# A change to a kernel

A Trainium2 kernel in Tile. Each change is traced through the code before it is run; then its result is given, and at the end why.

## The inputs

The reference program's inputs, by name, type and shape:

~~~text
x: float32 [4, 1024, 512]
ctx_1024: float32 [4, 1024, 512]
L0_xattn_Wq: float32 [512, 512]
L0_xattn_Wk: float32 [512, 512]
L0_xattn_Wv: float32 [512, 512]
L0_xattn_bv: float32 [512]
L0_xattn_Wo: float32 [512, 512]
L0_xattn_bo: float32 [512]
L0_ffn_controller: float32 [512, 32, 4]
L0_ffn_f1: float32 [512, 32, 4, 32]
L0_ffn_bias: float32 [32, 4, 32]
L0_ffn_f2: float32 [32, 4, 32, 512]
~~~

## The kernel

This version passes the check below. Parts that the changes do not touch are left out, as marked.

~~~python
import math
from collections import deque
from contextlib import ExitStack
import concourse.bass as bass
import concourse.tile as tile
from concourse import mybir
from concourse.bass import ds, ts
from concourse.masks import make_identity
from concourse._compat import with_exitstack
F32 = mybir.dt.float32
BF16 = mybir.dt.bfloat16
AF = mybir.ActivationFunctionType
ALU = mybir.AluOpType
AX = mybir.AxisListType
PSUM = bass.MemoryType.PSUM
P = 128
EPS = 1e-5
NEG = -3.0e38
def layernorm_stats(nc, pool, x, n, eps_exp):
    stats = pool.tile([P, n, 6], F32, tag="ln_stats", name="ln_stats")
    mv = pool.tile([P, n, 2], F32, tag="ln_mv", name="ln_mv")
    rstd = pool.tile([P, n], F32, tag="ln_rstd", name="ln_rstd")
    for i in range(n):
        nc.vector.bn_stats(stats[:, i, :], x[:, i, :])
        nc.vector.bn_aggr(mv[:, i, :], stats[:, i, :])
    nc.vector.tensor_scalar_add(rstd, mv[:, :, 1], EPS)
# ... lines 27 to 33 stand in the diff
    HD = 32
    NC = D // P
# ... lines 36 to 59 stand in the diff
        nc.sync.dma_start(w, src.rearrange("(c p) n -> p c n", p=P))
        weights[key] = w
    cts, xnTs = {}, {}
    def load_ctx(b, half):
# ... lines 64 to 350 stand in the diff
            return False
        now[0] += part[0]
# ... lines 353 to 485 stand in the diff
    ident, _, mhalf = consts
    N, D = x2_dram.shape
    ES, F, T = 128, 32, 32
    G = N // T
    NT = N // P
    NC = D // P
    NQ = ES // 4
    GH = G // 2
    keep = ctx.enter_context(tc.tile_pool(name="ffn_keep", bufs=1))
    permT = keep.tile([ES, N], F32, tag="permT", name="permT")
    inner = keep.tile([P, NQ, G], F32, tag="inner", name="inner")
    bias_sb = keep.tile([P, NQ], F32, tag="bias", name="bias_sb")
    nc.sync.dma_start(bias_sb, biasT)
    with ExitStack() as first:
        rows = first.enter_context(tc.tile_pool(name="ffn_rows", bufs=1))
        xn = rows.tile([P, NT, D], F32, tag="xn2", name="xn2")
        perm = rows.tile([P, NT, ES], F32, tag="perm", name="perm")
        with ExitStack() as routing:
            rpool = routing.enter_context(tc.tile_pool(name="ffn_route", bufs=2))
            rw = routing.enter_context(tc.tile_pool(name="ffn_route_w", bufs=1))
            ps_x = routing.enter_context(tc.tile_pool(name="ps_x", bufs=3, space=PSUM))
            ps_l = routing.enter_context(tc.tile_pool(name="ps_l", bufs=2, space=PSUM))
            ctrl_sb = rw.tile([P, NC, ES], F32, tag="ctrl", name="ctrl_sb")
# ... lines 509 to 511 left out
            NB = 4
            for q in range(NT // NB):
                xt = rpool.tile([P, NB, D], F32, tag="xt", name=f"xt2_{q}")
                nc.sync.dma_start(
                    xt, x2_dram[ts(q, NB * P), :].rearrange("(t p) d -> p t d", p=P)
                )
                mv, rstd = layernorm_stats(nc, rpool, xt, NB, mhalf)
                xnT = rpool.tile([P, NC, NB * P], F32, tag="xnT", name=f"xnT2_{q}")
                for i in range(NB):
                    t = q * NB + i
                    nc.vector.tensor_scalar(
                        xn[:, t, :], xt[:, i, :], mv[:, i, 0:1], rstd[:, i : i + 1],
                        ALU.subtract, ALU.mult,
                    )
                    px = ps_x.tile([P, NC, P], F32, tag="px", name=f"px2_{t}")
                    for c in range(NC):
                        nc.tensor.transpose(px[:, c, :], xn[:, t, ts(c, P)], ident)
                    nc.scalar.copy(xnT[:, :, ts(i, P)], px)
                pl = ps_l.tile([ES, NB * P], F32, tag="pl", name=f"pl_{q}")
                for c in range(NC):
                    nc.tensor.matmul(
                        pl, lhsT=ctrl_sb[:, c, :], rhs=xnT[:, c, :],
                        start=(c == 0), stop=(c == NC - 1),
                    )
                ng = NB * P // T
                lg = rpool.tile([ES, ng, T], F32, tag="lg", name=f"lg_{q}")
                nc.vector.tensor_tensor(
                    lg, pl.rearrange("e (g t) -> e g t", t=T),
                    tie_sb.unsqueeze(1).to_broadcast([ES, ng, T]), ALU.add,
                )
                mx = rpool.tile([ES, ng], F32, tag="mx", name=f"mx_{q}")
                nc.vector.tensor_reduce(mx, lg, AX.X, ALU.max)
                nc.vector.tensor_tensor(
                    permT[:, ts(q, NB * P)].rearrange("e (g t) -> e g t", t=T), lg,
                    mx.unsqueeze(2).to_broadcast([ES, ng, T]), ALU.is_equal,
                )
                pp = ps_x.tile([P, NB, ES], F32, tag="px", name=f"pp_{q}")
                for i in range(NB):
                    nc.tensor.transpose(pp[:, i, :], permT[:, ts(q * NB + i, P)], ident)
                nc.scalar.copy(perm[:, ts(q, NB), :], pp)
        dpool = first.enter_context(tc.tile_pool(name="ffn_disp", bufs=2))
        f1pool = first.enter_context(tc.tile_pool(name="ffn_f1", bufs=6))
        ps_d = first.enter_context(tc.tile_pool(name="ps_d", bufs=4, space=PSUM))
        ps_i = first.enter_context(tc.tile_pool(name="ps_i", bufs=4, space=PSUM))
        TH = NT // 2
        QB = NQ // 4
        def load_f1(half, c, k):
            f1k = f1pool.tile([P, QB * P], F32, tag="f1", name=f"f1_{half}_{c}_{k}")
            nc.sync.dma_start(f1k, f1[ts(c, P), ts(k, QB * P)])
            return f1k
        def dispatch(half, c, disp, tb):
            disp_v = disp.rearrange("p e (r t) -> p r e t", r=4)
            pds = [
                ps_d.tile([P, 4, ES], F32, tag="pd", name=f"pd_{half}_{c}_{tb}_{r}")
                for r in range(4)
            ]
            for i in range(4):
                t = half * TH + tb * 4 + i
                for r in range(4):
                    nc.tensor.matmul(
                        pds[r][:, i, :],
                        lhsT=xn[ts(r, T), t, ts(c, P)],
                        rhs=perm[ts(r, T), t, :],
                        start=True, stop=True,
                    )
            for r in range(4):
                dst = disp_v[:, r, :, ts(tb, 4)]
# ... lines 579 to 581 left out
                else:
                    nc.scalar.copy(dst, src)
        def products(c, disp, f1k, pi, k):
            for q in range(QB):
                nq = k * QB + q
                for j in range(4):
                    nc.tensor.matmul(
                        pi[ts(j, F), q, :],
                        lhsT=f1k[:, ds((q * 4 + j) * F, F)],
                        rhs=disp[:, 16 * (nq // 4) + 4 * j + nq % 4, :],
                        start=(c == 0 and q == 0), stop=(c == NC - 1),
                        skip_group_check=True,
                    )
        def add_bias(half, pi, k):
            for q in range(QB):
                nq = k * QB + q
                nc.scalar.activation(
                    inner[:, nq, ts(half, GH)], pi[:, q, :], AF.Relu, bias=bias_sb[:, nq : nq + 1],
                )
        stages = [(half, c) for half in range(2) for c in range(NC)]
        before, pis = None, None
        order = {mybir.EngineType.PE, mybir.EngineType.DVE, mybir.EngineType.Activation}
        with tc.manual_schedule(engines=order):
            for half, c in stages + [(None, None)]:
                if c is not None:
                    disp = dpool.tile([P, ES, GH], F32, tag="disp", name=f"disp_{half}_{c}")
                if before and before[1] == 0:
                    pis = [
                        ps_i.tile([P, QB, GH], F32, tag="pi", name=f"pi_{before[0]}_{k}")
                        for k in range(4)
                    ]
                for k in range(4):
                    if c is not None:
                        dispatch(half, c, disp, k)
                    if before:
                        products(before[1], before[2], load_f1(before[0], before[1], k), pis[k], k)
                        if before[1] == NC - 1:
                            add_bias(before[0], pis[k], k)
                before = (half, c, disp)
    with ExitStack() as second:
# ... lines 622 to 629 stand in the diff
        x2_v = x2_dram.rearrange("(a t p) d -> a p t d", p=P, t=4)
        out_v = out.rearrange("(a t p) d -> a p t d", p=P, t=4)
        def evict(on_vector, dst, src):
            if on_vector:
                nc.vector.tensor_copy(dst, src)
            else:
                nc.scalar.copy(dst, src)
        def second_layer(dq, m, y):
            f2t = f2pool.tile([P, 4, DW], F32, tag="f2", name=f"f2_{dq}_{m}")
            nc.sync.dma_start(f2t, f2[dq, m])
            pys = [ps_y.tile([G, 4, DW], F32, tag="py", name=f"py_{dq}_{m}_{j}") for j in range(4)]
            for i in range(4):
                for j in range(4):
                    nc.tensor.matmul(
                        pys[j][:, i, :], lhsT=inner[ts(j, F), 4 * m + i, :],
                        rhs=f2t[ts(j, F), i, :], start=True, stop=True,
                    )
            for j in range(4):
                evict(
                    j == 0 or (j == 2 and dq == 0), y[:, :, ds(16 * m + 4 * j, 4)],
# ... lines 650 to 656 stand in the diff
        def combine(dq, a, yT):
            xt = xpool.tile([P, 4, DW], F32, tag="xr", name=f"xr_{dq}_{a}")
            nc.sync.dma_start(xt, x2_v[a, :, :, ts(dq, DW)])
            po = ps_o.tile([P, 4, DW], F32, tag="po", name=f"po2_{dq}_{a}")
            for i in range(4):
                t = 4 * a + i
                for r in range(4):
                    nc.tensor.matmul(
                        po[ts(r, T), i, :], lhsT=permT[:, ds(t * P + r * T, T)],
                        rhs=yT[:, (t // 16) * GH + r * 16 + t % 16, :], start=True, stop=True,
                    )
            nc.vector.tensor_tensor(xt, po, xt, ALU.add)
            nc.gpsimd.dma_start(out_v[a, :, :, ts(dq, DW)], xt)
        yT = None
        order = {mybir.EngineType.PE, mybir.EngineType.DVE, mybir.EngineType.Activation}
        with tc.manual_schedule(engines=order):
            for dq in range(DQ + 1):
                before = yT
                if dq < DQ:
                    y = ypool.tile([G, DW, ES], F32, tag="y", name=f"y_{dq}")
                for m in range(NM):
                    if dq < DQ:
                        second_layer(dq, m, y)
                    if dq:
                        combine(dq - 1, m, before)
                if dq < DQ:
                    yT = ypool.tile([ES, G, DW], F32, tag="yT", name=f"yT_{dq}")
                    for k in range(DW // 4):
                        turn(dq, k, y, yT)
@with_exitstack
def xattn_ffn(ctx: ExitStack, tc, x, ctxT, wqT, wkT, wvT, bv, woT, bo, ctrl, f1, biasT, f2, tie, out):
    nc = tc.nc
    B, S, D = x.shape
    N = B * S
    cpool = ctx.enter_context(tc.tile_pool(name="consts", bufs=1))
    dram = ctx.enter_context(tc.tile_pool(name="scratch", bufs=1, space=bass.MemoryType.DRAM))
    ident = cpool.tile([P, P], F32, tag="ident", name="ident")
    make_identity(nc, ident)
    ident16 = cpool.tile([P, P], BF16, tag="ident16", name="ident16")
    nc.vector.tensor_copy(ident16, ident)
    mhalf = cpool.tile([P, 4], F32, tag="mhalf", name="mhalf")
# ... lines 698 to 705 stand in the diff
    import concourse.bacc as bacc
    from concourse.bass_utils import run_bass_kernel_spmd
    a = {k.replace("L0_", ""): np.asarray(v) for k, v in inputs.items()}
    B, S, D = a["x"].shape
    tie = np.arange(32, dtype=np.float32) * (np.float32(1e-6) / np.float32(31))
    arrays = {
        "x": a["x"],
        "ctxT": a["ctx_1024"].transpose(0, 2, 1),
        "wqT": a["xattn_Wq"].T,
        "wkT": a["xattn_Wk"].T,
        "wvT": a["xattn_Wv"].T,
        "bv": a["xattn_bv"],
        "woT": a["xattn_Wo"].T,
        "bo": a["xattn_bo"],
        "ctrl": a["ffn_controller"].reshape(D, 8, 4, 4).transpose(0, 1, 3, 2).reshape(D, 128),
        "f1": a["ffn_f1"].reshape(D, 4096),
        "biasT": a["ffn_bias"].reshape(32, 128).T,
        "f2": a["ffn_f2"].reshape(8, 4, 128, 4, 128).transpose(3, 0, 2, 1, 4),
# ... lines 724 to 727 left out
    args = [
        nc.dram_tensor(k, v.shape, mybir.dt.from_np(v.dtype), kind="ExternalInput").ap()
        for k, v in arrays.items()
    ]
    out = nc.dram_tensor("out_dram", (B * S, D), F32, kind="ExternalOutput").ap()
# ... lines 733 to 735 left out
    return r.results[0]["out_dram"].reshape(B, S, D)
~~~

## The check

Each version is built for the chip and then run in the instruction-level simulator with its race detector on. The run must end, and the outputs must be finite and agree with the reference within bounds. A version can fail by a data race, a semaphore race, a deadlock, NaN or inf, wrong values, a read of memory that it has not written, or a refusal by the build. The simulator fills memory that was never written with NaN and refuses most reads of bytes that still belong to an earlier tile. Tile gives a tile its slot at its first write; tiles of one tag take their slots in the order in which the code first writes them, while other ready work may be reordered; a deadlock over slots is found when the kernel is built.

## Change 1, to the kernel above

~~~diff
--- before.py
+++ after.py
@@ -27,7 +27,7 @@
     nc.gpsimd.tensor_tensor(rstd, rstd, eps_exp[:, :n], ALU.pow)
     return mv, rstd
 @with_exitstack
-def attention_phase(ctx: ExitStack, tc, consts, x, ctxT, wqT, wkT, wvT, bv, woT, bo, x2_dram):
+def attention_phase(ctx: ExitStack, tc, consts, x, ctxT, wqT, wkT, wvT, bv, woT, bo, at_dram, x2_dram):
     nc = tc.nc
     ident, ident16, mhalf = consts
     B, D, S = ctxT.shape
@@ -36,24 +36,28 @@
     NT = S // P
     R = P // HD
     HS = 512
+    QS = 256
     scale = 1.0 / math.sqrt(HD)
     NU = B * NC
-    LARGE, SMALL, TURN = 0.86, 0.11, 0.09
-    now, dve, act, bank = [0.0], [0.0], [0.0], [0.0]
+    LARGE, SMALL = 0.86, 0.11
+    now, dve, act = [0.0], [0.0], [0.0]
+    bank = deque([0.0] * 2)
     def given(engine, cost):
         engine[0] = max(engine[0], now[0] + 0.2) + cost
         return engine[0]
     wpool = ctx.enter_context(tc.tile_pool(name="attn_w", bufs=1))
-    cpool = ctx.enter_context(tc.tile_pool(name="attn_ctx", bufs=3))
-    kvpool = ctx.enter_context(tc.tile_pool(name="attn_kv", bufs=3))
+    cpool = ctx.enter_context(tc.tile_pool(name="attn_ctx", bufs=2))
+    kvpool = ctx.enter_context(tc.tile_pool(name="attn_kv", bufs=2))
     qpool = ctx.enter_context(tc.tile_pool(name="attn_q", bufs=2))
-    ppool = ctx.enter_context(tc.tile_pool(name="attn_p", bufs=6))
-    apool = ctx.enter_context(tc.tile_pool(name="attn_acc", bufs=4))
+    ppool = ctx.enter_context(tc.tile_pool(name="attn_p", bufs=14))
+    apool = ctx.enter_context(tc.tile_pool(name="attn_acc", bufs=6))
+    mpool = ctx.enter_context(tc.tile_pool(name="attn_max", bufs=2))
     spool = ctx.enter_context(tc.tile_pool(name="attn_small", bufs=2))
     opool = ctx.enter_context(tc.tile_pool(name="attn_out", bufs=2))
-    ps_s = ctx.enter_context(tc.tile_pool(name="ps_s", bufs=3, space=PSUM))
+    ps_s = ctx.enter_context(tc.tile_pool(name="ps_s", bufs=2, space=PSUM))
     ps_av = ctx.enter_context(tc.tile_pool(name="ps_av", bufs=1, space=PSUM))
-    ps_m = ctx.enter_context(tc.tile_pool(name="ps_m", bufs=1, space=PSUM))
+    ps_c = ctx.enter_context(tc.tile_pool(name="ps_c", bufs=1, space=PSUM))
+    ps_m = ctx.enter_context(tc.tile_pool(name="ps_m", bufs=2, space=PSUM))
     weights = {}
     def load_weight(key, src):
         w = wpool.tile([P, NC, D], F32, tag=f"w_{key}", name=f"w_{key}")
@@ -64,287 +68,298 @@
         ct = cpool.tile([P, NC, HS], F32, tag="ct", name=f"ct_{b}_{half}")
         nc.sync.dma_start(ct, ctxT[b, :, ts(half, HS)].rearrange("(c p) t -> p c t", p=P))
         cts[b, half] = ct
-    def load_step(b, half):
-        load_ctx(b, half)
-        return
-        yield
-    x_t = x.rearrange("b (h t p) d -> b h p t d", p=P, t=4)
+    x_t = x.rearrange("b (h t p) d -> b h p t d", p=P, t=2)
     def ln_steps(b):
         held, ready = {}, {}
-        def load(half):
-            if half == 0:
-                xnTs[b] = qpool.tile([P, NC, S], F32, tag="xnT", name=f"xnT_{b}", bufs=1)
-            xt = qpool.tile([P, 4, D], F32, tag="xt", name=f"xt_{b}_{half}", bufs=1)
-            nc.sync.dma_start(xt, x_t[b, half])
-            held[half] = xt
+        def load(pair):
+            if pair < NT // 2:
+                xt = qpool.tile([P, 2, D], F32, tag="xt", name=f"xt_{b}_{pair}")
+                nc.sync.dma_start(xt, x_t[b, pair])
+                held[pair] = xt
         def center(t):
-            half, i = divmod(t, 4)
+            pair, i = divmod(t, 2)
             if i == 0:
-                held[half] = (held[half], *layernorm_stats(nc, spool, held[half], 4, mhalf))
-            xt, mv, rstd = held[half]
-            xn = qpool.tile([P, D], F32, tag="xn", name=f"xn_{b}_{t}")
+                held[pair] = (held[pair], *layernorm_stats(nc, spool, held[pair], 2, mhalf))
+            xt, mv, rstd = held[pair]
+            xn = xt[:, i, :]
             nc.vector.tensor_scalar(
-                xn, xt[:, i, :], mv[:, i, 0:1], rstd[:, i : i + 1], ALU.subtract, ALU.mult
+                xn, xn, mv[:, i, 0:1], rstd[:, i : i + 1], ALU.subtract, ALU.mult
             )
             ready[t] = xn
         def step(t):
-            if t % 4 < 3:
+            if t == 0:
+                xnTs[b] = qpool.tile([P, NC, S], F32, tag="xnT", name=f"xnT_{b}", bufs=1)
+            if t + 1 < NT:
                 center(t + 1)
+                given(dve, 1.0)
             xn = ready.pop(t)
             px = ps_m.tile([P, NC, P], F32, tag="pm", name=f"px_{b}_{t}")
             for c in range(NC):
                 nc.tensor.transpose(px[:, c, :], xn[:, ts(c, P)], ident)
             yield 4 * SMALL, act, 0.6
             nc.scalar.copy(xnTs[b][:, :, ts(t, P)], px)
+            if t % 2:
+                load(t // 2 + 2)
         return load, center, step
     ks, vs, qs = {}, {}, {}
-    def kq_steps(u):
+    def k_step(u, half):
         b, hc = divmod(u, NC)
-        def k_step(half):
-            if half == 0:
-                ks[u] = kvpool.tile([P, S], F32, tag="kT", name=f"kT_{u}")
-            pk = ps_m.tile([P, HS], F32, tag="pm", name=f"pk_{u}_{half}")
+        if half == 0:
+            ks[u] = kvpool.tile([P, S], F32, tag="kT", name=f"kT_{u}")
+        pk = ps_m.tile([P, HS], F32, tag="pm", name=f"pk_{u}_{half}")
+        for c in range(NC):
+            nc.tensor.matmul(
+                pk, lhsT=weights["k"][:, c, ts(hc, P)], rhs=cts[b, half][:, c, :],
+                start=(c == 0), stop=(c == NC - 1),
+            )
+            yield (LARGE,) if c < NC - 1 else (LARGE, act, 0.6)
+        nc.scalar.copy(ks[u][:, ts(half, HS)], pk)
+    def q_step(u, half):
+        b, hc = divmod(u, NC)
+        if half == 0:
+            qs[u] = kvpool.tile([P, S], F32, tag="qT", name=f"qT_{u}")
+        pq = ps_m.tile([P, HS], F32, tag="pm", name=f"pq_{u}_{half}")
+        for c in range(NC):
+            nc.tensor.matmul(
+                pq, lhsT=weights["q"][:, c, ts(hc, P)], rhs=xnTs[b][:, c, ts(half, HS)],
+                start=(c == 0), stop=(c == NC - 1),
+            )
+            yield (LARGE,) if c < NC - 1 else (LARGE, act, 0.6)
+        nc.scalar.activation(qs[u][:, ts(half, HS)], pq, AF.Copy, scale=scale)
+    def v_step(u, half):
+        b, hc = divmod(u, NC)
+        if half == 0:
+            vs[u] = kvpool.tile([P, NT, P], F32, tag="v", name=f"v_{u}")
+        pv = ps_m.tile([P, 4, P], F32, tag="pm", name=f"pv_{u}_{half}")
+        for t in range(4):
             for c in range(NC):
                 nc.tensor.matmul(
-                    pk, lhsT=weights["k"][:, c, ts(hc, P)], rhs=cts[b, half][:, c, :],
+                    pv[:, t, :], lhsT=cts[b, half][:, c, ts(t, P)],
+                    rhs=weights["v"][:, c, ts(hc, P)],
                     start=(c == 0), stop=(c == NC - 1),
                 )
-                yield (LARGE,) if c < NC - 1 else (LARGE, act, 0.6)
-            nc.scalar.copy(ks[u][:, ts(half, HS)], pk)
-        def q_step(half):
-            if half == 0:
-                qs[u] = kvpool.tile([P, S], F32, tag="qT", name=f"qT_{u}")
-            pq = ps_m.tile([P, HS], F32, tag="pm", name=f"pq_{u}_{half}")
-            for c in range(NC):
-                nc.tensor.matmul(
-                    pq, lhsT=weights["q"][:, c, ts(hc, P)], rhs=xnTs[b][:, c, ts(half, HS)],
-                    start=(c == 0), stop=(c == NC - 1),
-                )
-                yield (LARGE,) if c < NC - 1 else (LARGE, act, 0.6)
-            nc.scalar.activation(qs[u][:, ts(half, HS)], pq, AF.Copy, scale=scale)
-        return [q_step(0), q_step(1)], [k_step(0), k_step(1)]
-    def v_steps(u):
-        b, hc = divmod(u, NC)
-        def v_step(half):
-            if half == 0:
-                vs[u] = kvpool.tile([P, NT, P], F32, tag="v", name=f"v_{u}", bufs=2)
-            pv = ps_m.tile([P, 4, P], F32, tag="pm", name=f"pv_{u}_{half}")
-            for t in range(4):
-                for c in range(NC):
-                    nc.tensor.matmul(
-                        pv[:, t, :], lhsT=cts[b, half][:, c, ts(t, P)],
-                        rhs=weights["v"][:, c, ts(hc, P)],
-                        start=(c == 0), stop=(c == NC - 1),
-                    )
-                yield (LARGE,) if t < 3 else (LARGE, dve, 0.7)
-            nc.vector.tensor_tensor(
-                vs[u][:, ts(half, 4), :], pv,
-                bv_sb[:, ts(hc, P)].unsqueeze(1).to_broadcast([P, 4, P]), ALU.add,
-            )
-        return [v_step(0), v_step(1)]
-    atTs = {}
+            yield (LARGE,) if t < 3 else (LARGE, dve, 0.7)
+        nc.vector.tensor_tensor(
+            vs[u][:, ts(half, 4), :], pv,
+            bv_sb[:, ts(hc, P)].unsqueeze(1).to_broadcast([P, 4, P]), ALU.add,
+        )
     residuals = {}
-    def load_residual(b, t):
-        xt = opool.tile([P, D], F32, tag="xr", name=f"xr_{b}_{t}", bufs=3)
-        nc.sync.dma_start(xt, x[b, ts(t, P), :])
+    def load_rows(b, t):
+        if t < NT:
+            at = opool.tile([P, NC, P], F32, tag="atl", name=f"atl_{b}_{t}")
+            nc.sync.dma_start(at, at_dram[b][:, ts(t, P)].rearrange("(c p) q -> p c q", p=P))
+            xt = opool.tile([P, D], F32, tag="xr", name=f"xr_{b}_{t}", bufs=3)
+            nc.sync.dma_start(xt, x[b, ts(t, P), :])
+            residuals[b, t] = (at, xt)
+    def o_step(b, t, ahead=True):
+        if (b, t) not in residuals:
+            load_rows(b, t)
+        if ahead:
+            load_rows(b, t + 1)
+        at, xt = residuals.pop((b, t))
         nc.gpsimd.tensor_tensor(xt, xt, bo_sb, ALU.add)
-        residuals[b, t] = xt
-    def o_step(b, t, pool=ps_m, tag="pm", ahead=None):
-        if (b, t) not in residuals:
-            load_residual(b, t)
-        if ahead:
-            load_residual(*ahead)
-        po = pool.tile([P, D], F32, tag=tag, name=f"po_{b}_{t}")
+        po = ps_m.tile([P, D], F32, tag="pm", name=f"po_{b}_{t}")
         for c in range(NC):
             nc.tensor.matmul(
-                po, lhsT=atTs[b * NC + c][:, ts(t, P)], rhs=weights["o"][:, c, :],
+                po, lhsT=at[:, c, :], rhs=weights["o"][:, c, :],
                 start=(c == 0), stop=(c == NC - 1),
             )
             yield (LARGE,) if c < NC - 1 else (LARGE, dve, 0.7)
-        xt = residuals.pop((b, t))
         nc.vector.tensor_tensor(xt, po, xt, ALU.add)
-        nc.gpsimd.dma_start(x2_dram[ds(b * S + t * P, P), :], xt)
-    masks = []
-    for name, base in (("first", 0), ("strict", -1)):
-        m = wpool.tile([P, P], BF16, tag=f"mask_{name}", name=f"mask_{name}")
-        nc.gpsimd.memset(m, 0.0)
-        nc.gpsimd.affine_select(
-            out=m, in_=m, compare_op=ALU.is_ge, fill=NEG, base=base,
-            pattern=[[-(P + 2), P]], channel_multiplier=P + 1,
-        )
-        masks.append(m)
+        nc.sync.dma_start(x2_dram[ds(b * S + t * P, P), :], xt)
     ones16 = wpool.tile([P, P], BF16, tag="ones16", name="ones16")
     nc.gpsimd.memset(ones16, 1.0)
     pick = wpool.tile([P, 4, HD], F32, tag="pick", name="pick")
-    spread = wpool.tile([P, 4, P], F32, tag="spread", name="spread")
     nc.gpsimd.memset(pick, 0.0)
     for g in range(4):
         for m in range(g, HD, 4):
             nc.gpsimd.memset(pick[:, g, m : m + 1], 1.0)
-        nc.vector.tensor_copy(
-            spread[:, g, :].rearrange("p (r m) -> p r m", m=HD),
-            ident.rearrange("p (r m) -> p r m", m=HD)[:, :, g : g + 1].to_broadcast([P, R, HD]),
-        )
     mxs_tiles = []
     for n in range(2):
-        m = wpool.tile([P, 4, R, HD], BF16, tag=f"mxs{n}", name=f"mxs{n}")
+        m = wpool.tile([P, 2, R, HD], BF16, tag=f"mxs{n}", name=f"mxs{n}")
         nc.vector.memset(m, 0.0)
         mxs_tiles.append(m)
+    steps = [(u, qq, p) for u in range(NU) for qq in range(4) for p in range(qq + 1)]
+    NS = len(steps)
+    LAG = 6
+    banks, scores, mxs, sums, avs, raws, mbs, atTs = {}, {}, {}, {}, {}, {}, {}, {}
+    def width(s):
+        u, qq, p = steps[s]
+        return HS if p < qq else QS + P
+    def score(s):
+        u, qq, p = steps[s]
+        scs = [ps_s.tile([P, 2, HS], F32, tag="sc", name=f"sc_{s}_{g}") for g in range(2)]
+        for a in range(2):
+            n = min(QS, width(s) - a * QS)
+            for r in range(R):
+                rr = ds(r * HD, HD)
+                nc.tensor.matmul(
+                    scs[r // 2][:, r % 2, ds(a * QS, n)], lhsT=ks[u][rr, ts(2 * p + a, P)],
+                    rhs=qs[u][rr, ds((qq + 1) * QS - n, n)], start=True, stop=True,
+                )
+        banks[s] = scs
+        now[0] += 0.2 + 0.9 * width(s) / HS
+    def keep(s, g):
+        st = ppool.tile([P, 2, HS], F32, tag="st", name=f"st_{s}_{g}")
+        scores[s, g] = st
+        nc.scalar.copy(st[:, :, : width(s)], banks[s][g][:, :, : width(s)])
+        given(act, 0.1 + 2.0e-3 * width(s))
+    def mask(s, g):
+        u, qq, p = steps[s]
+        if p < qq:
+            return
+        st = scores[s, g].rearrange("p h (a q) -> p h a q", q=P)
+        parts = [(st[:, :, 0:3:2, :], -1)] if qq else [(st[:, :, 0:1, :], 0), (st[:, :, 2:3, :], -1)]
+        for d, base in parts:
+            nc.gpsimd.affine_select(
+                out=d, in_=d, compare_op=ALU.is_ge, fill=NEG, base=base,
+                pattern=[[0, 2], [0, d.shape[2]], [P + 1, P]], channel_multiplier=-(P + 2),
+            )
+    def gather(s, g, engine, tiles, pool, tag, op):
+        u, qq, p = steps[s]
+        st = scores[s, g]
+        first = p == 0
+        if first:
+            tiles[u, qq, g] = pool.tile([P, 2, QS], F32, tag=tag, name=f"{tag}_{u}_{qq}_{g}")
+        to = tiles[u, qq, g]
+        if p < qq:
+            if first:
+                engine.tensor_tensor(to, st[:, :, :QS], st[:, :, QS:], op)
+            else:
+                engine.tensor_tensor(to, to, st[:, :, :QS], op)
+                engine.tensor_tensor(to, to, st[:, :, QS:], op)
+        elif first:
+            engine.tensor_copy(to[:, :, :P], st[:, :, :P])
+            engine.tensor_tensor(to[:, :, P:], st[:, :, P:QS], st[:, :, QS : QS + P], op)
+        else:
+            engine.tensor_tensor(to, to, st[:, :, :QS], op)
+            engine.tensor_tensor(to[:, :, P:], to[:, :, P:], st[:, :, QS : QS + P], op)
+    def add_max(s, g):
+        gather(s, g, nc.vector, mxs, mpool, f"mx{g}", ALU.max)
+        given(dve, 0.2 + 2.0e-3 * width(s))
+    def add_sum(s, g):
+        gather(s, g, nc.gpsimd, sums, apool, "acc", ALU.add)
     nms, mxTs = {}, {}
-    pieces = [(i, c0, min(HS, (i + 1) * P - c0)) for i in range(NT) for c0 in range(0, (i + 1) * P, HS)]
-    def score_piece(u, k):
-        i, c0, n = pieces[k]
-        kT, qT = ks[u], qs[u]
-        half = i // 4
-        if (u, half) not in nms:
-            nms[u, half] = spool.tile([P, 2, 4, R], F32, tag=f"nm{half}", name=f"nm_{u}_{half}")
-        nm = nms[u, half]
-        scs = [
-            ps_s.tile([P, 2, HS], F32, tag="sc", name=f"sc_{u}_{k}_{g}") for g in range(2)
-        ]
-        diag = c0 + n == (i + 1) * P
+    def reduce_max(u, qq, i):
+        if i == 0:
+            nms[u, qq] = spool.tile([P, 2, R], F32, tag="nm", name=f"nm_{u}_{qq}")
+        pt = ps_c.tile([P, R, P], F32, tag="pc", name=f"pt_{u}_{qq}_{i}")
         for r in range(R):
-            rr = ds(r * HD, HD)
+            nc.tensor.transpose(pt[:, r, :], mxs[u, qq, r // 2][:, r % 2, ts(i, P)], ident)
+        now[0] += 4 * SMALL
+        nc.vector.tensor_reduce(nms[u, qq][:, i, :], pt, AX.X, ALU.max, negate=True)
+        given(dve, 0.65)
+    def split_max(u, qq):
+        n = nms.pop((u, qq))
+        rows = mxs_tiles[qq % 2]
+        nc.vector.tensor_copy(rows[:, :, :, 0], n)
+        rest = spool.tile([P, 2, R], F32, tag="rest", name=f"rest_{u}_{qq}")
+        nc.vector.tensor_tensor(rest, n, rows[:, :, :, 0], ALU.subtract)
+        nc.vector.tensor_copy(rows[:, :, :, 1], rest)
+        nc.vector.tensor_tensor(rest, rest, rows[:, :, :, 1], ALU.subtract)
+        nc.vector.tensor_copy(rows[:, :, :, 2], rest)
+        given(dve, 0.6)
+    def turn_max(u, qq):
+        rows = mxs_tiles[qq % 2]
+        pt = ps_c.tile([P, 2, P], BF16, tag="pc", name=f"pmx_{u}_{qq}")
+        for i in range(2):
+            nc.tensor.transpose(pt[:, i, :], rows[:, i].rearrange("p r m -> p (r m)"), ident16)
+        now[0] += 0.2
+        mxT = spool.tile([P, QS], BF16, tag="mxT", name=f"mxT_{u}_{qq}")
+        nc.vector.tensor_copy(mxT, pt.rearrange("p i q -> p (i q)"))
+        given(dve, 0.3)
+        mxTs[u, qq] = mxT
+    def spread_max(u, qq, g):
+        if g == 0:
+            mbs[u, qq] = mpool.tile([P, 2, 2, QS], F32, tag="mb", name=f"mb_{u}_{qq}")
+        pb = ps_c.tile([P, 2, QS], F32, tag="pc", name=f"pmb_{u}_{qq}_{g}")
+        for i in range(2):
+            rr = ds((2 * g + i) * HD, HD)
             nc.tensor.matmul(
-                scs[r // 2][:, r % 2, :n], lhsT=qT[rr, ts(i, P)], rhs=kT[rr, ds(c0, n)],
-                start=True, stop=not diag,
+                pb[:, i, :], lhsT=ones16[rr, :], rhs=mxTs[u, qq][rr, :], start=True, stop=True
             )
-        if diag:
+        now[0] += 0.25
+        nc.scalar.copy(mbs[u, qq][:, g], pb)
+        given(act, 0.6)
+    def subtract_max(s, g):
+        u, qq, p = steps[s]
+        st, mb = scores[s, g], mbs[u, qq][:, g]
+        if p < qq:
+            parts = [(st.rearrange("p h (a q) -> p h a q", q=QS), mb)]
+        else:
+            parts = [
+                (st[:, :, P : P + QS].rearrange("p h (a q) -> p h a q", q=P), mb[:, :, P:]),
+                (st[:, :, :P].unsqueeze(2), mb[:, :, :P]),
+            ]
+        for d, m in parts:
+            nc.vector.tensor_tensor(d, d, m.unsqueeze(2).to_broadcast(list(d.shape)), ALU.add)
+        given(dve, 0.1 + 2.0e-3 * width(s))
+    def exponent(s, g):
+        st = scores[s, g][:, :, : width(s)]
+        nc.scalar.activation(st, st, AF.Exp)
+        given(act, 0.1 + 2.0e-3 * width(s))
+    def weigh_values(s):
+        u, qq, p = steps[s]
+        if p == 0:
+            avs[u, qq] = ps_av.tile([P, QS], F32, tag="av", name=f"av_{u}_{qq}")
+        for a in range(2):
+            n = min(QS, width(s) - a * QS)
             for r in range(R):
+                rr = ds(r * HD, HD)
                 nc.tensor.matmul(
-                    scs[r // 2][:, r % 2, ds(n - P, P)], lhsT=ident16,
-                    rhs=masks[0 if i == 0 else 1], start=False, stop=True,
-                )
-        now[0] += LARGE * n / HS + TURN + (0.3 if diag else 0.0)
-        given(dve, 2 * (0.15 + 2.1e-3 * n))
+                    avs[u, qq][rr, QS - n :], lhsT=vs[u][:, 2 * p + a, rr],
+                    rhs=scores[s, r // 2][:, r % 2, ds(a * QS, n)],
+                    start=(p == 0 and a == 0), stop=(p == qq and a == 1),
+                )
+        now[0] += 0.25 + 0.9 * width(s) / HS
         for g in range(2):
-            nc.vector.tensor_reduce(
-                nm[:, c0 // HS, i % 4, ts(g, 2)], scs[g][:, :, :n], AX.X, ALU.max, negate=True
-            )
-    def split_maxima(u, half):
-        nm = nms.pop((u, half))
-        if half == 1:
-            nc.vector.tensor_tensor(nm[:, 0], nm[:, 0], nm[:, 1], ALU.min)
-        mxs = mxs_tiles[half]
-        n = nm[:, 0]
-        nc.vector.tensor_copy(mxs[:, :, :, 0], n)
-        rest = spool.tile([P, 4, R], F32, tag="rest", name=f"rest_{u}_{half}")
-        nc.vector.tensor_tensor(rest, n, mxs[:, :, :, 0], ALU.subtract)
-        nc.vector.tensor_copy(mxs[:, :, :, 1], rest)
-        nc.vector.tensor_tensor(rest, rest, mxs[:, :, :, 1], ALU.subtract)
-        nc.vector.tensor_copy(mxs[:, :, :, 2], rest)
-        given(dve, 1.0)
-        yield None
-        pt = ps_m.tile([P, 4, P], BF16, tag="pm", name=f"pmx_{u}_{half}")
-        for i in range(4):
-            nc.tensor.transpose(pt[:, i, :], mxs[:, i].rearrange("p r m -> p (r m)"), ident16)
-        yield 0.3, dve, 0.4
-        mxT = spool.tile([P, HS], BF16, tag=f"mxT{half}", name=f"mxT_{u}_{half}", bufs=1 + half)
-        nc.vector.tensor_copy(mxT, pt.rearrange("p i q -> p (i q)"))
-        mxTs[u, half] = mxT
-    blocks = [(h, j) for h in range(2) for j in range(4 * (h + 1))]
-    prs, accs, avs = {}, {}, {}
-    def first_query(h, j):
-        return max(0, j - 4 * h) * P
-    def key_block(u, k):
-        h, j = blocks[k]
-        kT, qT, mxT = ks[u], qs[u], mxTs[u, h]
-        q0 = first_query(h, j)
-        n = HS - q0
-        scs = [
-            ps_s.tile([P, 2, HS], F32, tag="sc", name=f"st_{u}_{k}_{g}") for g in range(2)
-        ]
-        for r in range(R):
-            rr = ds(r * HD, HD)
-            nc.tensor.matmul(
-                scs[r // 2][:, r % 2, :n], lhsT=kT[rr, ts(j, P)],
-                rhs=qT[rr, ds(h * HS + q0, n)], start=True, stop=False,
-            )
-        for r in range(R):
-            rr = ds(r * HD, HD)
-            nc.tensor.matmul(
-                scs[r // 2][:, r % 2, :n], lhsT=ones16[rr, :], rhs=mxT[rr, ds(q0, n)],
-                start=False, stop=True,
-            )
-        now[0] += (LARGE * 1.25) * n / HS + TURN
-        given(act, 2 * (0.2 + 1.8e-3 * n))
-        prs[u, k] = []
-        for g in range(2):
-            pr = ppool.tile([P, 2, HS], F32, tag="pr", name=f"pr_{u}_{k}_{g}")
-            nc.scalar.activation(pr[:, :, :n], scs[g][:, :, :n], AF.Exp)
-            if j >= 4 * h:
-                d = pr[:, :, :P]
-                nc.gpsimd.affine_select(
-                    out=d, in_=d, compare_op=ALU.is_ge, fill=0.0, base=0 if j == 0 else -1,
-                    pattern=[[0, 2], [P + 1, P]], channel_multiplier=-(P + 2),
-                )
-            prs[u, k].append(pr)
-    def add_sums(u, k, g, engine):
-        h, j = blocks[k]
-        q0 = first_query(h, j)
-        n = HS - q0
-        pr = prs[u, k][g]
-        if j == 1:
-            acc = apool.tile([P, 2, HS], F32, tag="acc", name=f"acc_{u}_{h}_{g}")
-            accs[u, h, g] = acc
-            before = prs[u, k - 1][g]
-            if q0:
-                engine.tensor_copy(acc[:, :, :q0], before[:, :, :q0])
-            engine.tensor_tensor(acc[:, :, q0:], before[:, :, q0:], pr[:, :, :n], ALU.add)
-        elif j > 1:
-            acc = accs[u, h, g][:, :, q0:]
-            engine.tensor_tensor(acc, acc, pr[:, :, :n], ALU.add)
-        if engine is nc.vector and j:
-            given(dve, 0.1 + 2.2e-3 * n)
-    def weigh_values(u, k):
-        h, j = blocks[k]
-        q0 = first_query(h, j)
-        last = 4 * (h + 1) - 1
-        if j == 0:
-            avs[u, h] = ps_av.tile([P, HS], F32, tag="av", name=f"av_{u}_{h}")
-        pr = prs[u, k]
-        for r in range(R):
-            rr = ds(r * HD, HD)
-            nc.tensor.matmul(
-                avs[u, h][rr, q0:], lhsT=vs[u][:, j, rr], rhs=pr[r // 2][:, r % 2, : HS - q0],
-                start=(j == 0), stop=(j == last),
-            )
-        now[0] += LARGE * (HS - q0) / HS + TURN
-        if j == last:
-            given(act, 0.6)
-            raw = opool.tile([P, HS], F32, tag="raw", name=f"raw_{u}_{h}", bufs=1)
-            nc.scalar.copy(raw, avs.pop((u, h)))
-            avs[u, h] = raw
-        if k:
-            prs.pop((u, k - 1), None)
-    def normalize(u, h):
+            scores.pop((s, g))
+        if p == qq:
+            h, i = divmod(qq, 2)
+            if i == 0:
+                raws[u, h] = opool.tile([P, HS], F32, tag="raw", name=f"raw_{u}_{h}", bufs=3)
+            nc.scalar.copy(raws[u, h][:, ts(i, QS)], avs.pop((u, qq)))
+            given(act, 0.4)
+    rds = {}
+    def denominators(u, h):
         pd = ps_m.tile([P, P], F32, tag="pm", name=f"pd_{u}_{h}")
         for g in range(4):
             for r in range(R):
                 nc.tensor.matmul(
                     pd[ds(r * HD, HD), :], lhsT=pick[:, g, :],
-                    rhs=accs[u, h, r // 2][:, r % 2, ts(g, P)],
+                    rhs=sums[u, 2 * h + g // 2, r // 2][:, r % 2, ts(g % 2, P)],
                     start=(g == 0), stop=(g == 3),
                 )
-        yield 0.9, dve, 1.0
+        now[0] += 0.9
         rd = spool.tile([P, P], F32, tag="rd", name=f"rd_{u}_{h}")
         nc.vector.reciprocal(rd, pd)
-        yield None
+        single_given(dve, 1.0)
+        rds[u, h] = rd
+    def normalize(u, h):
+        b, hc = divmod(u, NC)
+        rd = rds.pop((u, h))
         pb = ps_m.tile([P, 4, P], F32, tag="pm", name=f"pb_{u}_{h}")
         for g in range(4):
-            nc.tensor.matmul(pb[:, g, :], lhsT=spread[:, g, :], rhs=rd, start=True, stop=True)
-        yield 4 * 2 * SMALL, dve, 0.7
-        if h == 0:
-            atTs[u] = opool.tile([P, S], F32, tag="atT", name=f"atT_{u}", bufs=7)
-        nc.vector.tensor_tensor(
-            atTs[u][:, ts(h, HS)], avs.pop((u, h)), pb.rearrange("p g q -> p (g q)"), ALU.mult
-        )
-    fill, soon = deque(), deque()
+            for r in range(R):
+                rr = ds(r * HD, HD)
+                nc.tensor.matmul(
+                    pb[rr, g, :],
+                    lhsT=ident[rr, ds(r * HD + g, 1)].to_broadcast([HD, HD]),
+                    rhs=rd[rr, :], start=True, stop=True,
+                )
+        now[0] += 0.9
+        single_given(dve, 0.7)
+        raw = raws.pop((u, h))
+        nc.vector.tensor_tensor(raw, raw, pb.rearrange("p g q -> p (g q)"), ALU.mult)
+        nc.sync.dma_start(at_dram[b][ts(hc, P), ts(h, HS)], raw)
+    fill = deque()
     open_step, owed = [None], [0.0]
+    def single_given(engine, cost):
+        bank.append(given(engine, cost))
+        bank.popleft()
     def run(step):
         for part in step:
-            if part:
-                now[0] += part[0]
+            now[0] += part[0]
     def advance(step):
         part = next(step, None)
         if part is None:
@@ -353,133 +368,128 @@
         owed[0] -= part[0]
         if len(part) == 1:
             return True
-        bank[0] = given(part[1], part[2])
-        more = next(step, "end")
-        if more is None:
-            soon.append((now[0] + 1.5, step))
+        single_given(part[1], part[2])
+        next(step, None)
         return False
-    def choose(force):
-        for i in range(len(soon)):
-            if soon[i][0] <= now[0] or (force and not fill):
-                step = soon[i][1]
-                del soon[i]
-                return step
-        return fill.popleft() if fill else None
+    def one_part():
+        if open_step[0] is None:
+            if not fill:
+                return False
+            open_step[0] = fill.popleft()[1]
+        if not advance(open_step[0]):
+            open_step[0] = None
+        return True
     def slot(credit):
         owed[0] += credit
         while owed[0] > 0:
-            if open_step[0] is None:
-                if now[0] < bank[0]:
-                    return
-                open_step[0] = choose(False)
-                if open_step[0] is None:
-                    return
-            if not advance(open_step[0]):
-                open_step[0] = None
-    def one_part():
-        if open_step[0] is None:
-            open_step[0] = choose(True)
-        if not advance(open_step[0]):
-            open_step[0] = None
-    def begin(step, wait):
-        next(step)
-        soon.append((now[0] + wait, step))
+            if not one_part():
+                owed[0] = 0.0
     load_weight("q", wqT)
     ln_load, ln_center, ln_step = ln_steps(0)
     ln_load(0)
+    ln_load(1)
     ln_center(0)
     load_ctx(0, 0)
     load_weight("k", wkT)
-    for t in range(4):
+    for t in range(NT):
         run(ln_step(t))
-    ln_load(1)
-    ln_center(4)
-    load_ctx(0, 1)
-    load_weight("v", wvT)
-    bv_sb = wpool.tile([P, D], F32, tag="bv", name="bv_sb")
-    nc.sync.dma_start(bv_sb, bv.partition_broadcast(P))
-    bo_sb = wpool.tile([P, D], F32, tag="bo", name="bo_sb")
-    nc.sync.dma_start(bo_sb, bo.partition_broadcast(P))
-    load_weight("o", woT)
+        if t == 3:
+            load_ctx(0, 1)
+            load_weight("v", wvT)
+            bv_sb = wpool.tile([P, D], F32, tag="bv", name="bv_sb")
+            nc.sync.dma_start(bv_sb, bv.partition_broadcast(P))
+            bo_sb = wpool.tile([P, D], F32, tag="bo", name="bo_sb")
+            nc.sync.dma_start(bo_sb, bo.partition_broadcast(P))
+            load_weight("o", woT)
+    for half in range(2):
+        run(q_step(0, half))
+        run(k_step(0, half))
+    NSU = NS // NU
+    NEVER = NS + LAG
+    next_ln = None
+    def ended(s):
+        if 0 <= s < NS and steps[s][1] == steps[s][2]:
+            return steps[s][:2]
+    for s in range(NS + LAG + 2):
+        u, i = divmod(s, NSU)
+        if i == 0 and u < NU:
+            b, hc = divmod(u, NC)
+            begin = s + NSU
+            more = b < B - 1
+            todo = [(LAG, 4, v_step(0, half)) for half in range(2)] if u == 0 else []
+            if more and hc == 3:
+                for half in range(2):
+                    load_ctx(b + 1, half)
+                todo += [(NEVER, 0.5, next_ln[2](t)) for t in range(4, NT)]
+            if u + 1 < NU:
+                for half in range(2):
+                    todo.append((begin + 3 * half, 4, q_step(u + 1, half)))
+                if more and hc == 2:
+                    next_ln = ln_steps(b + 1)
+                    next_ln[0](0)
+                    next_ln[0](1)
+                    next_ln[1](0)
+                    todo += [(NEVER, 0.5, next_ln[2](t)) for t in range(4)]
+                for half in range(2):
+                    todo.append((begin + 3 * half, 4, k_step(u + 1, half)))
+                for half in range(2):
+                    todo.append((begin + LAG, 4, v_step(u + 1, half)))
+            if b > 0:
+                ends = (2, 4, 6, 8) if more else (1, 2, 4, 8)
+                for t in range(ends[hc - 1] if hc else 0, ends[hc]):
+                    todo.append((NEVER, 4, o_step(b - 1, t)))
+            fill.extend((d, step) for d, _, step in todo)
+            owed[0] = 0.0
+            credit = sum(cost for _, cost, _ in todo) * LARGE / NSU
+        if s < NS:
+            while any(d <= s for d, _ in fill) or (open_step[0] and i in (0, 3, LAG)):
+                one_part()
+            score(s)
+        for g in range(2):
+            if 0 <= s - LAG < NS:
+                exponent(s - LAG, g)
+            if s < NS:
+                keep(s, g)
+        for g in range(2):
+            if 0 <= s - LAG < NS:
+                add_sum(s - LAG, g)
+            if s < NS:
+                mask(s, g)
+        if 0 <= s - 1 < NS:
+            for g in range(2):
+                add_max(s - 1, g)
+        last, older = ended(s - 1), ended(s - 2)
+        summed, weighed = ended(s - LAG - 1), ended(s - LAG - 2)
+        slot(credit * 0.25)
+        if older:
+            spread_max(*older, 0)
+        if summed and summed[1] % 2:
+            denominators(summed[0], summed[1] // 2)
+        slot(credit * 0.15)
+        if older:
+            spread_max(*older, 1)
+        if last:
+            reduce_max(*last, 0)
+        if weighed and weighed[1] % 2:
+            normalize(weighed[0], weighed[1] // 2)
+        slot(credit * 0.2)
+        if last:
+            reduce_max(*last, 1)
+            split_max(*last)
+        for g in range(2):
+            if 0 <= s - LAG + 1 < NS:
+                subtract_max(s - LAG + 1, g)
+        slot(credit * 0.4)
+        if last:
+            turn_max(*last)
+        if 0 <= s - LAG < NS:
+            weigh_values(s - LAG)
+        if s == NS - NSU + 4 + LAG:
+            fill.extend((NEVER, o_step(B - 1, t, ahead=t < 3)) for t in range(4))
+    while one_part():
+        pass
     for t in range(4, NT):
-        run(ln_step(t))
-    for steps in kq_steps(0):
-        for step in steps:
-            run(step)
-    def o_todo(b, t0, t1):
-        return [o_step(b, t, ahead=(b, t + 1) if t + 1 < NT else None) for t in range(t0, t1)]
-    STEPS = len(blocks)
-    LAG = 2
-    pending, sums = deque(), deque()
-    next_ln = None
-    for u in range(-1, NU):
-        b, hc = divmod(u, NC)
-        q_todo, k_todo = kq_steps(u + 2) if u + 2 < NU else ([], [])
-        v_todo = v_steps(u + 1) if u + 1 < NU else []
-        more = 0 <= b < B - 1
-        rows = []
-        if b > 0:
-            if hc == 0:
-                load_residual(b - 1, 0)
-            ends = (4, 6, 8, 8) if more else (2, 4, 8, 8)
-            rows = o_todo(b - 1, ends[hc - 1] if hc else 0, ends[hc])
-        norm = []
-        if more and hc == 1:
-            next_ln = ln_steps(b + 1)
-            next_ln[0](0)
-            next_ln[1](0)
-            norm = [next_ln[2](t) for t in range(4)]
-            load_ctx(b + 1, 0)
-        elif more and hc == 2:
-            next_ln[0](1)
-            next_ln[1](4)
-            norm = [next_ln[2](t) for t in range(4, NT)]
-        if more and hc == 2:
-            fill.extend(q_todo[:1] + norm + v_todo + [load_step(b + 1, 1)])
-            fill.extend(q_todo[1:] + k_todo + rows)
-        else:
-            fill.extend(q_todo + v_todo + k_todo + norm + rows)
-        total = 4 * LARGE * (len(fill) - len(norm)) + 4 * SMALL * len(norm) + 4.0
-        owed[0] = 0.0
-        for k in range(STEPS):
-            if u + 1 < NU:
-                score_piece(u + 1, k)
-                if k == 4:
-                    begin(split_maxima(u + 1, 0), 3.0)
-                if k == STEPS - 1:
-                    begin(split_maxima(u + 1, 1), 3.0)
-            slot(total / (2 * STEPS))
-            if u >= 0:
-                h, j = blocks[k]
-                while (u, h) not in mxTs:
-                    one_part()
-                key_block(u, k)
-            if sums:
-                sums.popleft()()
-            if len(pending) == LAG or (pending and u < 0):
-                pending.popleft()()
-            if u >= 0:
-                def add(u=u, k=k):
-                    add_sums(u, k, 0, nc.vector)
-                def weigh(u=u, k=k):
-                    weigh_values(u, k)
-                    h, j = blocks[k]
-                    if j == 4 * (h + 1) - 1:
-                        soon.append((now[0], normalize(u, h)))
-                add_sums(u, k, 1, nc.gpsimd)
-                sums.append(add)
-                pending.append(weigh)
-            slot(total / (2 * STEPS))
-        while fill or open_step[0]:
-            one_part()
-    while sums:
-        sums.popleft()()
-    while pending:
-        pending.popleft()()
-    while soon or open_step[0]:
-        one_part()
-    for t in range(NT):
-        run(o_step(B - 1, t, ps_s, "sc", (B - 1, t + 1) if t + 1 < NT else None))
+        run(o_step(B - 1, t))
 @with_exitstack
 def ffn_phase(ctx: ExitStack, tc, consts, x2_dram, ctrl, f1, biasT, f2, tie, out):
     nc = tc.nc
@@ -622,8 +632,7 @@
         f2pool = second.enter_context(tc.tile_pool(name="ffn_f2", bufs=6))
         ypool = second.enter_context(tc.tile_pool(name="ffn_y", bufs=1))
         xpool = second.enter_context(tc.tile_pool(name="ffn_x", bufs=4))
-        ps_y = second.enter_context(tc.tile_pool(name="ps_y", bufs=4, space=PSUM))
-        ps_t = second.enter_context(tc.tile_pool(name="ps_t", bufs=2, space=PSUM))
+        ps_y = second.enter_context(tc.tile_pool(name="ps_y", bufs=6, space=PSUM))
         ps_o = second.enter_context(tc.tile_pool(name="ps_o", bufs=2, space=PSUM))
         DQ, NM = f2.shape[0], f2.shape[1]
         DW = D // DQ
@@ -650,7 +659,7 @@
                     pys[j].rearrange("g i d -> g d i"),
                 )
         def turn(dq, k, y, yT):
-            pt = ps_t.tile([ES, 4, G], F32, tag="pt", name=f"pt_{dq}_{k}")
+            pt = ps_y.tile([ES, 4, G], F32, tag="py", name=f"pt_{dq}_{k}")
             for i in range(4):
                 nc.tensor.transpose(pt[:, i, :], y[:, 4 * k + i, :], ident)
             evict(k % 2 == 0, yT[:, :, ts(k, 4)], pt.rearrange("e i g -> e g i"))
@@ -698,8 +707,9 @@
     nc.gpsimd.memset(mhalf, -0.5)
     consts = (ident, ident16, mhalf)
     x2_dram = dram.tile([N, D], F32, tag="x2d", name="x2_dram")
+    at_dram = [dram.tile([D, S], F32, tag=f"atd{b}", name=f"at_dram{b}") for b in range(B)]
     with tc.manual_schedule(engines={mybir.EngineType.PE, mybir.EngineType.DVE, mybir.EngineType.Activation, mybir.EngineType.Pool}):
-        attention_phase(tc, consts, x, ctxT, wqT, wkT, wvT, bv, woT, bo, x2_dram)
+        attention_phase(tc, consts, x, ctxT, wqT, wkT, wvT, bv, woT, bo, at_dram, x2_dram)
     ffn_phase(tc, consts, x2_dram, ctrl, f1, biasT, f2, tie, out)
 def kernel(**inputs):
     import numpy as np
~~~

### Trace

1. Hunks in order.
- `attention_phase` gains `at_dram`.
- Pools: ps_s goes from 3 to 2, a new ps_c has 1, ps_m goes to 2, ppool to 14, apool to 6. mpool is new, and cpool and kvpool go to 2.
- LayerNorm loads pairs and centres in place.
- k, q, v and o become plain generators; o reads attention rows back from `at_dram`.
- Scores are computed once, key-major. They are kept in SBUF as `st`, masked, max-gathered, shifted, exponentiated and weighed, with LAG = 6.
- `spread_max` and `denominators` are new; `normalize` is rewritten, as is the driver loop.
- In the FFN, `turn` takes its tile from ps_y (6, tag py).
- `at_dram` tiles are added per batch.

2. Shapes: ctrl and f2 give D = 512, so NC = 4 and R = 4. NM = 8 blocks of 512 rows give N = 4096. HS = 512 with two halves gives S = 1024, B = 4, NU = 16. NSU = 1+2+3+4 = 10, NS = 160.

3. Does PSUM fit? `sc` is [P,2,512] F32, 2 banks, times 2 = 4. av 1, pc 1, pm 2. Total 8. In the FFN, 6 + 2 = 8. Both fit.

4. SBUF bytes per partition: ppool 14*4096 = 57344; apool 12288; mpool 8192 + 8192 = 16384; cpool 16384; kvpool 24576; qpool 8192 + 16384 = 24576; wpool 32768 + 4096 + 256 + 512 + 1024 = 38656; spool about 2432; opool 4096 + 6144 + 6144 = 16384; consts about 800. The sum is 209824, against about 208 KiB. It fits by about 3 KiB.

5. Is `st` indexed correctly? At p == qq, width is 384. Columns 0:128 hold key block 2qq with the first queries, 128:256 the same keys with the second queries, 256:384 key block 2qq+1 with the second queries. `st[:, :, 0:3:2, :]` picks the two diagonal blocks. Base is 0 only for block 0, so query 0 keeps key 0. `gather` adds 128:256 and 256:384 into `to[:, :, P:]`. `subtract_max` uses `mb[:, :, P:]` for both. The values agree, and -3e38 plus a finite number exponentiates to 0.

6. Is `st` short of slots? At iteration s, `keep(s)` is the first write while steps s-6 to s-1 are live (12 tiles). With two more it is 14. `weigh_values(s - LAG)` ends s-6 later in the same iteration. Exactly enough. `acc`: four for one h plus two of the next qq before `denominators` makes 6, also exact.

7. `mb` has two slots. Step 9 (qq 3) is spread at iteration 11, step 10 at 12, step 12 at 14. `subtract_max(9)` is also in iteration 14, after `spread_max`. So the ACT copy into the third mb waits for DVE work that is written later. Does this close a cycle? PE stops at the second `pb`, since ps_c has one slot. DVE before `subtract_max(9)` needs `add_max(13)`, whose inputs are earlier. No `reduce_max` falls there, as step 13 does not end a qq. Fill at i = 4 for u = 1 is at about parts 10 to 12 of 24, which is `k_step`, with no DVE work. For later units with 26 to 34 parts, i = 4 also falls in k. For u = 15, the o step open at i = 3 is finished there by `open_step[0] and i in (0, 3, LAG)`. No cycle was found: DVE proceeds and frees the slot.

8. kT, qT, v with two slots: kT of u+1 replaces u-1, whose scores end before i = 0. v's first write comes at i = 6 or later, after `weigh_values` of u-1 at i = 5. Ordered.

9. xnT has one slot. At hc == 2 the q steps of hc 3 precede `next_ln[2](t)` in `todo`, so old readers come first. In-place centring happens after `layernorm_stats` of both rows at i == 0.

10. `at_dram`: `o_step(b - 1, 0)` starts late in unit (b,0). Its columns t < 4 need h = 0 of unit (b-1,3), normalized at i = 0. The row 4 load comes only in a later unit. For the last batch, s == 160 is where `normalize(15, 0)` is emitted, before the fill. Both sides are Tile DRAM tiles, so the DMA read follows the written rows.

11. Score matmuls contract over 32 partitions, so r is a row tile. `scs[r // 2][:, r % 2, ...]` gives each r its own bank; a = 0 and a = 1 in one bank use the same row tile. No two row tiles share a bank. `weigh_values` contracts over 128 partitions and places outputs in column tiles. `start` at p == 0, a == 0 covers all 256 columns of its quadrant, and later writes accumulate. Fine.

12. `spread_max`: `pb = ps_c.tile([P, 2, QS], F32, ...)` is 2*256*4 = 2048 bytes, exactly one bank. For g = 0, i = 0 uses `ones16[0:32, :]` and `mxT[0:32, :]`, row tile 0, into columns 0:256, all 128 partitions. i = 1 uses partitions 32:64, row tile 1, into columns 256:512 of the same bank, all four quadrants. Does anything order the two? They are consecutive on PE with no instruction between them. The Trainium skill's PSUM page says different row tiles cannot access one bank at once, that software must synchronize them, and that the collision was measured at 4 or more columns. Its TensorE page says matmuls in distinct row groups run concurrently, starting about 4 ns apart. Tile gives two TensorE instructions queue order only, which does not suffice across row tiles. At 256 columns each, the writes overlap. The first case is s = 2, unit 0, qq 0, g = 0, and it recurs in every spread.

13. `normalize` also puts four row tiles in one bank, but output `pb[rr, g, :]` keeps row tile r to quadrant r. The measured collision was per bank and quadrant, so this is weaker. `ident[rr, ds(r * HD + g, 1)]` broadcast picks row g of each head, the right denominator.

14. FFN: `turn` shares py at the same one-bank size, and its readers are in order. It closes.

15. Weighing: spaces fit, indices and values agree, and the slot waits resolve. The fault left is the pair in `spread_max`, where row tiles 2g and 2g+1 write one bank and the same quadrants with no order. It exists on every schedule that keeps PE order. The forecast is a PSUM bank conflict; the doubt is whether the detector models pairs of matmuls.

Verdict before the run: it fails with a data race (chance of passing: 36 in 100).

### Result

The version failed with a data race.

~~~text
PsumBankConflict: PSUM bank conflict (core 0): PE WRITE(pmb_0_0_0_430) and the earlier PE WRITE(pmb_0_0_0_430) both use PSUM bank 5, partitions 0-31, and nothing orders them: the earlier instruction is PE instruction #118 and engine PE is only synchronized with PE instructions through #104. PSUM collision: two Tensor Engine matmuls from different row tiles (stationary operands at SBUF partitions 0 and 32, tiling mode 32x128) write the same PSUM bank quadrant (partitions 0-127 and 0-127) without ordering. The PE array runs different row tiles of one tiling mode concurrently; on trn2 this is NRT error 1004 (PSUM_COLLISION) at 4 or more fp32 columns per matmul and silently wrong sums at 1-2 columns.
Prior Instruction I-431 :  PE Matmult wait:S[DVE_49]>=44 out=[dt.float32@pmb_0_0_0_430_set:[[512, 128], [1, 256]]] in=[dt.bfloat16@mxT_0_0_398_set:[[256, 32], [1, 256]], dt.bfloat16@ones16_115_set:[[128, 32], [1, 128]]] start_tensor_calc=True stop_tensor_calc=True tile_size=(32, 128) tile_position=(0, 0) ldweights=False 
Current Instruction I-432 :  PE Matmult out=[dt.float32@pmb_0_0_0_430_set+256:[[512, 128], [1, 256]]] in=[dt.bfloat16@mxT_0_0_398_set+8192:[[256, 32], [1, 256]], dt.bfloat16@ones16_115_set+4096:[[128, 32], [1, 128]]] start_tensor_calc=True stop_tensor_calc=True tile_size=(32, 128) tile_position=(32, 0) ldweights=False  update:S[PE_49]+=2
Current Instruction Traceback:
  File
~~~

## Trying a fix

Step 12 found this fault: I-431 and I-432 are its pair i = 0 and i = 1 for unit 0, qq 0, g = 0, at tile_position (0, 0) and (32, 0). Full-height selectors remove the row tiles; PSUM has no spare bank. Elsewhere, row tiles keep separate banks or quadrants.

~~~diff
--- before.py
+++ after.py
@@ -168,6 +168,8 @@
         nc.vector.tensor_tensor(xt, po, xt, ALU.add)
         nc.sync.dma_start(x2_dram[ds(b * S + t * P, P), :], xt)
-    ones16 = wpool.tile([P, P], BF16, tag="ones16", name="ones16")
-    nc.gpsimd.memset(ones16, 1.0)
+    ones16 = wpool.tile([P, R, P], BF16, tag="ones16", name="ones16")
+    nc.vector.memset(ones16, 0.0)
+    for r in range(R):
+        nc.vector.memset(ones16[ds(r * HD, HD), r, :], 1.0)
     pick = wpool.tile([P, 4, HD], F32, tag="pick", name="pick")
     nc.gpsimd.memset(pick, 0.0)
@@ -275,7 +277,6 @@
         pb = ps_c.tile([P, 2, QS], F32, tag="pc", name=f"pmb_{u}_{qq}_{g}")
         for i in range(2):
-            rr = ds((2 * g + i) * HD, HD)
             nc.tensor.matmul(
-                pb[:, i, :], lhsT=ones16[rr, :], rhs=mxTs[u, qq][rr, :], start=True, stop=True
+                pb[:, i, :], lhsT=ones16[:, 2 * g + i, :], rhs=mxTs[u, qq], start=True, stop=True
             )
         now[0] += 0.25
~~~

Both matmuls now contract over 128 partitions, so queue order suffices. All rows of `mxT` are written and finite, and zero weights remove the other heads. `ones16` grows by 768 bytes, making about 210592 of about 212,800, so space should hold. The build already resolved the slots. The main doubt is a later fault that the early stop hid, such as `normalize`, whose row tiles share a bank but not a quadrant. Chance of passing: 77 in 100.

The patched version passed the check.

The pass bears out the cause. The patch cures the fault: both matmuls use the full array height, so no two row tiles meet. It gives up the packing into 32-row tiles, and their possible overlap, plus 768 bytes per partition. No other printed place shows the same slip. The pass does not show that setting `ones16` on VectorE mattered, and the patched version was not run on a chip.

## Why change 1 failed

The Trainium skill's PSUM page gives the rule: matmuls from different row tiles must not write one bank and quadrant at the same time, and software has to order them. In the passing kernel `key_block` also used `ones16[rr, :]`, but `scs[r // 2][:, r % 2, :n]` gave each r a bank of its own. A chip would be harmed: that page reports a hardware error for writes this wide.

The trace in hindsight. Step 12 decided it.

Step 7: "later units with 26 to 34 parts" is false. LayerNorm steps yield one part each, so units 2 to 14 have 28 to 36; 26 and 34 count those four as halves.

Step 8: "v's first write comes at i = 6 or later" is false. In a 32-part unit after unit 0 with nothing left over, six trips earn 19.2 parts, so the 20th part and the v write are issued in `slot(credit * 0.4)` at i = 5, before that trip's `weigh_values`. The slot wait still closes without a cycle.

Step 13's weaker suspicion, `normalize`, stands unchanged in the patched version, which passed. The step 15 doubt about pairs of matmuls is settled: the detector models them.

To carry over. When matmuls that contract over fewer than 128 partitions write one PSUM bank, list for each the start partition of its stationary operand, its tiling mode, its bank and its output quadrants; two different row tiles of one tiling mode in one bank and quadrant need real ordering, which PE queue order is not.
